# Start-up loading of the token-mixer weights: division of the DMAs between the Activation and SP queues, their semaphores, and the order of the weight preparation on ScalarE and GpSimd

A Trainium2 kernel in raw Bass, reviewed for correctness before it was run.

## The reference

~~~python
import numpy as np
import jax
import jax.numpy as jnp
def _softmax(x, axis=-1):
    return jax.nn.softmax(x, axis=axis)
def _gelu(x):
    return jax.nn.gelu(x, approximate=True)
def _silu(x):
    return jax.nn.silu(x)
def _sigmoid(x):
    return jax.nn.sigmoid(x)
def _layernorm(x, axis=-1, eps=1e-05):
    m = jnp.mean(x, axis=axis, keepdims=True)
    v = jnp.var(x, axis=axis, keepdims=True)
    return (x - m) / jnp.sqrt(v + eps)
def _scatter_add(tgt, idx, src, axis=0):
    return tgt.at[idx].add(src)
def _segment_sum(src, seg, n):
    return jax.ops.segment_sum(src, seg, n)
kernel_name = 'mk_vit_tower_d1_tok_img256_r4_666a66'
def setup_inputs(seed: int=0):
    np.random.seed(seed)
    _w = jnp.asarray
    def _rec_inputs():
        import jax
        import jax.numpy as jnp
        _rk = jax.random.key(seed)
        x = -0.000202321 + 1.00025 * jax.random.normal(jax.random.fold_in(_rk, 1), (8, 64, 56, 56), jnp.float32)
        return x
    x = _rec_inputs()
    def _L0_tok_setup():
        import jax, jax.numpy as jnp
        import numpy as np
        B, C, H, W = (8, 64, 56, 56)
        K = 3
        def _unfold3x3(x):
            b, c, h, w = x.shape
            xp = jnp.pad(x, ((0, 0), (0, 0), (1, 1), (1, 1)))
            patches = jnp.stack([xp[:, :, i:i + h, j:j + w] for i in range(K) for j in range(K)], axis=2)
            return patches.reshape(b, c * K * K, h * w).transpose(0, 2, 1)
        key = jax.random.key(seed)
        ks = jax.random.split(key, 8)
        d = C * K * K
        s1 = 1.0 / np.sqrt(d)
        s2 = 1.0 / np.sqrt(C)
        return {'x': jax.random.normal(ks[0], (B, C, H, W), jnp.float32), 'W1': jax.random.uniform(ks[1], (d, C), jnp.float32, -s1, s1), 'b1': jax.random.uniform(ks[2], (C,), jnp.float32, -s1, s1), 'W2': jax.random.uniform(ks[3], (C, d), jnp.float32, -s2, s2), 'b2': jax.random.uniform(ks[4], (d,), jnp.float32, -s2, s2), 'W3': jax.random.uniform(ks[5], (d, C), jnp.float32, -s1, s1), 'b3': jax.random.uniform(ks[6], (C,), jnp.float32, -s1, s1)}
    _L0_tok_all = _L0_tok_setup()
    _L0_tok_in = {k: v for k, v in _L0_tok_all.items() if k in ('W1', 'b1', 'W2', 'b2', 'W3', 'b3')}
    del _L0_tok_all
    def _L0_attn_setup():
        import jax, jax.numpy as jnp
        import numpy as np
        import math
        B_SZ, L_SEQ, IN_DIM, D_MODEL, OUT_DIM = (8, 1024, 64, 128, 64)
        RMIN, RMAX = (0.8, 0.99)
        def _reference_tuple_inner(inputs, nu_log, theta_log, gamma_log, B_re, B_im, C_re, C_im, D):
            skip = jnp.einsum('blh,dh->bld', inputs, D)
            L = inputs.shape[1]
            A = jnp.exp(jax.lax.complex(-jnp.exp(nu_log), jnp.exp(theta_log)))
            Bc = jax.lax.complex(B_re, B_im) * jnp.exp(gamma_log)[:, None]
            u = jnp.einsum('blh,dh->bld', inputs.astype(jnp.complex64), Bc)
            H = A[:, None] ** jnp.arange(L)
            n = 2 * L
            h_f = jnp.fft.fft(H, n=n, axis=1)
            u_f = jnp.fft.fft(u, n=n, axis=1)
            x = jnp.fft.ifft(u_f * h_f.T, axis=1)[:, :L]
            y = jnp.einsum('blh,nh->bln', x, jax.lax.complex(C_re, C_im)).real + skip
            return (x, y)
        key = jax.random.key(seed)
        ks = jax.random.split(key, 9)
        inputs = jax.random.normal(ks[0], (B_SZ, L_SEQ, IN_DIM), dtype=jnp.float32)
        u1 = jax.random.uniform(ks[1], (D_MODEL,), dtype=jnp.float32)
        u2 = jax.random.uniform(ks[2], (D_MODEL,), dtype=jnp.float32)
        nu_log = jnp.log(-0.5 * jnp.log(u1 * (RMAX + RMIN) * (RMAX - RMIN) + RMIN ** 2))
        theta_log = jnp.log(2 * math.pi * u2)
        gamma_log = jnp.sqrt(1.0 - jnp.exp(-jnp.exp(nu_log)) ** 2)
        B_re = jax.random.uniform(ks[3], (D_MODEL, IN_DIM), dtype=jnp.float32) / math.sqrt(2 * IN_DIM)
        B_im = jax.random.uniform(ks[4], (D_MODEL, IN_DIM), dtype=jnp.float32) / math.sqrt(2 * IN_DIM)
        C_re = jax.random.uniform(ks[5], (OUT_DIM, D_MODEL), dtype=jnp.float32) / math.sqrt(D_MODEL)
        C_im = jax.random.uniform(ks[6], (OUT_DIM, D_MODEL), dtype=jnp.float32) / math.sqrt(D_MODEL)
        D = jax.random.uniform(ks[7], (OUT_DIM, IN_DIM), dtype=jnp.float32) / math.sqrt(IN_DIM)
        return {'inputs': inputs, 'nu_log': nu_log, 'theta_log': theta_log, 'gamma_log': gamma_log, 'B_re': B_re, 'B_im': B_im, 'C_re': C_re, 'C_im': C_im, 'D': D}
    _L0_attn_all = _L0_attn_setup()
    _L0_attn_in = {k: v for k, v in _L0_attn_all.items() if k in ('nu_log', 'theta_log', 'gamma_log', 'B_re', 'B_im', 'C_re', 'C_im', 'D')}
    del _L0_attn_all
    def _L0_ffn_setup():
        import jax, jax.numpy as jnp
        import numpy as np
        BN_EPS = 0.001
        def _bn(h, g, b, m, v):
            return g * (h - m) * jax.lax.rsqrt(v + BN_EPS) + b
        key = jax.random.key(seed)
        ks = jax.random.split(key, 8)
        B, F, Df = (64, 64, 64)
        E, H, D = (8, 64, 64)
        s1 = 1.0 / np.sqrt(Df)
        s2 = 1.0 / np.sqrt(H)
        return {'x': jax.random.normal(ks[0], (B, F, Df), jnp.float32), 'Wr': jax.random.normal(ks[1], (Df, E), jnp.float32) * s1, 'br': jnp.zeros((E,), jnp.float32), 'W1': jax.random.normal(ks[2], (E, Df, H), jnp.float32) * s1, 'b1': jnp.zeros((E, H), jnp.float32), 'g1': jnp.ones((E, H), jnp.float32), 'be1': jnp.zeros((E, H), jnp.float32), 'm1': jnp.zeros((E, H), jnp.float32), 'v1': jnp.ones((E, H), jnp.float32), 'W2': jax.random.normal(ks[3], (E, H, H), jnp.float32) * s2, 'b2': jnp.zeros((E, H), jnp.float32), 'g2': jnp.ones((E, H), jnp.float32), 'be2': jnp.zeros((E, H), jnp.float32), 'm2': jnp.zeros((E, H), jnp.float32), 'v2': jnp.ones((E, H), jnp.float32), 'Wo': jax.random.normal(ks[4], (E, H, D), jnp.float32) * s2, 'bo': jnp.zeros((E, D), jnp.float32)}
    _L0_ffn_all = _L0_ffn_setup()
    _L0_ffn_in = {k: v for k, v in _L0_ffn_all.items() if k in ('Wr', 'br', 'W1', 'b1', 'g1', 'be1', 'm1', 'v1', 'W2', 'b2', 'g2', 'be2', 'm2', 'v2', 'Wo', 'bo')}
    del _L0_ffn_all
    return {'x': x, 'L0_tok_W1': _L0_tok_in['W1'], 'L0_tok_b1': _L0_tok_in['b1'], 'L0_tok_W2': _L0_tok_in['W2'], 'L0_tok_b2': _L0_tok_in['b2'], 'L0_tok_W3': _L0_tok_in['W3'], 'L0_tok_b3': _L0_tok_in['b3'], 'L0_attn_nu_log': _L0_attn_in['nu_log'], 'L0_attn_theta_log': _L0_attn_in['theta_log'], 'L0_attn_gamma_log': _L0_attn_in['gamma_log'], 'L0_attn_B_re': _L0_attn_in['B_re'], 'L0_attn_B_im': _L0_attn_in['B_im'], 'L0_attn_C_re': _L0_attn_in['C_re'], 'L0_attn_C_im': _L0_attn_in['C_im'], 'L0_attn_D': _L0_attn_in['D'], 'L0_ffn_Wr': _L0_ffn_in['Wr'], 'L0_ffn_br': _L0_ffn_in['br'], 'L0_ffn_W1': _L0_ffn_in['W1'], 'L0_ffn_b1': _L0_ffn_in['b1'], 'L0_ffn_g1': _L0_ffn_in['g1'], 'L0_ffn_be1': _L0_ffn_in['be1'], 'L0_ffn_m1': _L0_ffn_in['m1'], 'L0_ffn_v1': _L0_ffn_in['v1'], 'L0_ffn_W2': _L0_ffn_in['W2'], 'L0_ffn_b2': _L0_ffn_in['b2'], 'L0_ffn_g2': _L0_ffn_in['g2'], 'L0_ffn_be2': _L0_ffn_in['be2'], 'L0_ffn_m2': _L0_ffn_in['m2'], 'L0_ffn_v2': _L0_ffn_in['v2'], 'L0_ffn_Wo': _L0_ffn_in['Wo'], 'L0_ffn_bo': _L0_ffn_in['bo']}
def reference(x, L0_tok_W1, L0_tok_b1, L0_tok_W2, L0_tok_b2, L0_tok_W3, L0_tok_b3, L0_attn_nu_log, L0_attn_theta_log, L0_attn_gamma_log, L0_attn_B_re, L0_attn_B_im, L0_attn_C_re, L0_attn_C_im, L0_attn_D, L0_ffn_Wr, L0_ffn_br, L0_ffn_W1, L0_ffn_b1, L0_ffn_g1, L0_ffn_be1, L0_ffn_m1, L0_ffn_v1, L0_ffn_W2, L0_ffn_b2, L0_ffn_g2, L0_ffn_be2, L0_ffn_m2, L0_ffn_v2, L0_ffn_Wo, L0_ffn_bo):
    import jax
    import jax.numpy as jnp
    def _L0_tok_ref(x, W1, b1, W2, b2, W3, b3):
        import jax, jax.numpy as jnp
        import numpy as np
        B, C, H, W = (8, 64, 56, 56)
        K = 3
        def _unfold3x3(x):
            b, c, h, w = x.shape
            xp = jnp.pad(x, ((0, 0), (0, 0), (1, 1), (1, 1)))
            patches = jnp.stack([xp[:, :, i:i + h, j:j + w] for i in range(K) for j in range(K)], axis=2)
            return patches.reshape(b, c * K * K, h * w).transpose(0, 2, 1)
        t = _unfold3x3(x)
        h1 = jax.nn.relu(jnp.einsum('bld,dc->blc', t, W1) + b1)
        s = jax.nn.sigmoid(jnp.einsum('blc,cd->bld', h1, W2) + b2)
        out = jnp.einsum('bld,dc->blc', t * s, W3) + b3
        return out
    def _L0_attn_ref(inputs, nu_log, theta_log, gamma_log, B_re, B_im, C_re, C_im, D):
        import jax, jax.numpy as jnp
        import numpy as np
        import math
        B_SZ, L_SEQ, IN_DIM, D_MODEL, OUT_DIM = (8, 1024, 64, 128, 64)
        RMIN, RMAX = (0.8, 0.99)
        def _reference_tuple_inner(inputs, nu_log, theta_log, gamma_log, B_re, B_im, C_re, C_im, D):
            skip = jnp.einsum('blh,dh->bld', inputs, D)
            L = inputs.shape[1]
            A = jnp.exp(jax.lax.complex(-jnp.exp(nu_log), jnp.exp(theta_log)))
            Bc = jax.lax.complex(B_re, B_im) * jnp.exp(gamma_log)[:, None]
            u = jnp.einsum('blh,dh->bld', inputs.astype(jnp.complex64), Bc)
            H = A[:, None] ** jnp.arange(L)
            n = 2 * L
            h_f = jnp.fft.fft(H, n=n, axis=1)
            u_f = jnp.fft.fft(u, n=n, axis=1)
            x = jnp.fft.ifft(u_f * h_f.T, axis=1)[:, :L]
            y = jnp.einsum('blh,nh->bln', x, jax.lax.complex(C_re, C_im)).real + skip
            return (x, y)
        return _reference_tuple_inner(inputs, nu_log, theta_log, gamma_log, B_re, B_im, C_re, C_im, D)[1]
    def _L0_ffn_ref(x, Wr, br, W1, b1, g1, be1, m1, v1, W2, b2, g2, be2, m2, v2, Wo, bo):
        import jax, jax.numpy as jnp
        import numpy as np
        BN_EPS = 0.001
        def _bn(h, g, b, m, v):
            return g * (h - m) * jax.lax.rsqrt(v + BN_EPS) + b
        feat = jnp.mean(x, axis=0)
        w = jax.nn.softmax(feat @ Wr + br, axis=-1)
        h = jnp.einsum('bfd,edh->bfeh', x, W1) + b1
        h = jax.nn.relu(_bn(h, g1, be1, m1, v1))
        h = jnp.einsum('bfeh,ehk->bfek', h, W2) + b2
        h = jax.nn.relu(_bn(h, g2, be2, m2, v2))
        y = jnp.einsum('bfeh,ehd->bfed', h, Wo) + bo
        return jnp.einsum('bfed,fe->bfd', y, w)
    h = _L0_tok_ref(x, L0_tok_W1, L0_tok_b1, L0_tok_W2, L0_tok_b2, L0_tok_W3, L0_tok_b3)
    h = h + _L0_attn_ref(_layernorm(h, axis=-1), L0_attn_nu_log, L0_attn_theta_log, L0_attn_gamma_log, L0_attn_B_re, L0_attn_B_im, L0_attn_C_re, L0_attn_C_im, L0_attn_D)
    h = h + _L0_ffn_ref(_layernorm(h, axis=-1), L0_ffn_Wr, L0_ffn_br, L0_ffn_W1, L0_ffn_b1, L0_ffn_g1, L0_ffn_be1, L0_ffn_m1, L0_ffn_v1, L0_ffn_W2, L0_ffn_b2, L0_ffn_g2, L0_ffn_be2, L0_ffn_m2, L0_ffn_v2, L0_ffn_Wo, L0_ffn_bo)
    return h
_drawn_inputs = setup_inputs
def setup_inputs(seed=0):
    import zlib
    import numpy as np
    out = dict(_drawn_inputs(seed))
    spreads = {'L0_ffn_br': (0.0, 0.1),
     'L0_ffn_b1': (0.0, 0.328),
     'L0_ffn_g1': (1.0, 0.2),
     'L0_ffn_be1': (0.0, 0.312),
     'L0_ffn_m1': (0.0, 0.332),
     'L0_ffn_v1': (1.0, 0.555),
     'L0_ffn_b2': (0.0, 0.1),
     'L0_ffn_g2': (1.0, 0.2),
     'L0_ffn_be2': (0.0, 0.1),
     'L0_ffn_m2': (0.0, 0.1),
     'L0_ffn_v2': (1.0, 0.6),
     'L0_ffn_bo': (0.0, 0.1)}
    factors = {'L0_tok_b1': 8.0}
    for name, (base, spread) in spreads.items():
        noise = np.random.default_rng([zlib.crc32(name.encode()), seed]).standard_normal(out[name].shape)
        drawn = base * np.exp(spread * noise) if base else spread * noise
        out[name] = jnp.asarray(drawn.astype(out[name].dtype))
    for name, factor in factors.items():
        out[name] = (out[name] * factor).astype(out[name].dtype)
    return out
~~~

## The kernel before

This version passed the check below.

Parts that the change does not touch are left out, as marked.

~~~python
from contextlib import ExitStack
import concourse.bass as bass
from concourse import mybir
F32 = mybir.dt.float32
F32R = mybir.dt.float32r
I32 = mybir.dt.int32
ALU = mybir.AluOpType
ACT = mybir.ActivationFunctionType
AX_X = mybir.AxisListType.X
NB, C, HH, WW = 8, 64, 56, 56
PAIRS = HH // 2
TOK = NB * WW
TAPS = 9
NS = 128
T = 4
J = WW // T
BJ = NB * J
CH = 2 * J
NE = 8
NQ = NE // 2
LN_EPS = 1e-5
BN_EPS = 1e-3
FULL = 6
LAST = 5
GBANKS = 4
TURN_BACK_AT = 1
FILLS = 20
S_TILES = [("s", k) for k in range(9)]
L_TILES = [("l1", 0), ("l1", 1)]
for _k in range(8):
    if _k + 2 < 8:
        L_TILES.append(("l1", _k + 2))
    L_TILES.append(("l2", _k))
G_TILES = S_TILES + L_TILES
NG = len(G_TILES)
LAG = {"s": 1, "l1": 4, "l2": 4}
PER = {"s": 9, "l1": 8, "l2": 8}
CONST_AT = {"ident": (128, 0, 128), "center": (128, 128, 128), "emask": (32, 256, 8), "ehalf": (32, 264, 128),
            "pmask": (32, 392, 2), "dup8": (8, 394, 32)}
CONST_COLUMNS = 426
# ... lines 41 to 64 left out
def after(eng, sem, step, per=1, n=None):
    if valid(step):
        eng.wait_ge(sem, per * step + (per if n is None else n))
def middle(ap, axis, n):
    v = ap.unsqueeze(axis)
# ... lines 70 to 72 left out
def build(nc, d, out):
    with ExitStack() as ctx:
        def sb(name, shape, dt=F32):
            return ctx.enter_context(nc.sbuf_tensor(name, shape, dt))
        def sem(name):
            return ctx.enter_context(nc.semaphore(name))
        bank = [ctx.enter_context(nc.psum_tensor(f"bank{i}", [128, 512], F32)) for i in range(8)]
        B_HO, B_FY, B_T, B_M = 4, 5, 6, 7
        consts = sb("consts", [128, CONST_COLUMNS])
        def constant(name):
            rows, at, columns = CONST_AT[name]
            return consts[0:rows, at:at + columns]
        ident, center, emask, ehalf, pmask, dup8 = (constant(n) for n in CONST_AT)
        ehalf_r = sb("ehalf_r", [32, 128], F32R)
        w_conv = sb("w_conv", [128, 4, 128])
        w_convC = sb("w_convC", [128, 2, C])
        w_conv_hi = sb("w_conv_hi", [128, 3, 128], F32R)
        w_conv_lo = sb("w_conv_lo", [128, 3, 128], F32R)
        b1col = sb("b1col", [128, 1])
        w2raw = sb("w2raw", [128, C * TAPS])
        w_gate = sb("w_gate", [128, 8, 128])
        w_gate_hi = sb("w_gate_hi", [128, 8, 128], F32R)
        w_gate_lo = sb("w_gate_lo", [128, 8, 128], F32R)
        w_gateB = sb("w_gateB", [128, 128])
        b2raw = sb("b2raw", [128, TAPS])
        b2col = sb("b2col", [128, 9])
        w_mixA = sb("w_mixA", [128, 8, C])
        w_mixB = sb("w_mixB", [128, 128])
        b3col = sb("b3col", [128, 1])
        logs = sb("logs", [128, 3])
        exps = sb("exps", [128, 3])
        mags = sb("mags", [128, 2])
# ... lines 105 to 150 left out
        h1s = sb("h1s", [128, 2, 2, TOK], F32R)
        gate = sb("gate", [128, 4, TOK])
        gated = sb("gated", [128, 4, TOK])
        h = sb("h", [128, 2, TOK])
# ... lines 155 to 168 left out
        h2 = sb("h2", [128, 2, TOK])
        fsum = sb("fsum", [128, WW])
        lmax = sb("lmax", [WW, 2])
        lsub = sb("lsub", [WW, 16])
        lexp = sb("lexp", [WW, 16])
        lsum = sb("lsum", [WW, 2])
        lrec = sb("lrec", [WW, 2])
        wfull = sb("wfull", [WW, 16])
        wtok = sb("wtok", [128, 32])
        wmask = sb("wmask", [32, 8, WW], F32R)
        wts = sb("wts", [32, WW])
        csts = sb("csts", [128, WW])
        h2c = sb("h2c", [128, TOK])
        wbs = sb("wbs", [128, 8, WW])
        z1 = sb("z1", [128, 4, TOK])
        z2 = sb("z2", [128, 4, TOK])
        fin = sb("fin", [128, TOK])
        ostage = sb("ostage", [BJ, 2, 2, T * C])
        (consts_in, tok_in, ssm_in, ffn_in, logs_in, pads_zeroed, gate_assembled, tok_high, tok_weights, exps_ready, angles_ready, trig_ready, g_ready,
         win_turned, ct_turned, ct_ready, lag_made, ssm_weights, bnvar_ready, bnpow_ready,
         pcol_made, adiag_ready, arow_made, c2m_ready, cst_made, ffn_weights, dve_chain, x_split, xlo_ready,
         h1hi_ready, h1s_ready, wfull_ready, whi_ready, csts_ready, h2c_ready) = [sem(n) for n in (
             "consts_in", "tok_in", "ssm_in", "ffn_in", "logs_in", "pads_zeroed", "gate_assembled", "tok_high", "tok_weights", "exps_ready", "angles_ready", "trig_ready",
             "g_ready", "win_turned", "ct_turned", "ct_ready", "lag_made", "ssm_weights",
             "bnvar_ready", "bnpow_ready", "pcol_made", "adiag_ready", "arow_made", "c2m_ready", "cst_made", "ffn_weights", "dve_chain",
             "x_split", "xlo_ready", "h1hi_ready", "h1s_ready", "wfull_ready", "whi_ready", "csts_ready", "h2c_ready")]
        x_in = [sem("x_in0"), sem("x_in1")]
        stored = [sem("stored0"), sem("stored1")]
        (conv_done, h1_ready, s_done, gate_ready, gated_ready, mix_part, h_ready,
         ft_done, sq_ready, ssum_ready, var_ready, rstd_ready, xnt_ready, bt_done, xn_ready,
         u_done, m_ready, uin_ready, carry_a, carry_b, carry_ready, z_ready, n_ready, st_ready, y_done, h2_ready,
         fsum_ready, rt_done, lmax_ready, lsub_ready, lexp_ready, lsum_ready, lrec_ready, wtok_ready, wt_done, wmask_ready,
         wts_ready, wb_done, wbs_ready, l1_done, z1_ready, l2_done, z2_ready, l3_part, fin_ready,
         ot_done, out_ready) = [sem(n) for n in (
             "conv_done", "h1_ready", "s_done", "gate_ready", "gated_ready", "mix_part", "h_ready",
             "ft_done", "sq_ready", "ssum_ready", "var_ready", "rstd_ready", "xnt_ready", "bt_done", "xn_ready",
             "u_done", "m_ready", "uin_ready", "carry_a", "carry_b", "carry_ready", "z_ready", "n_ready", "st_ready", "y_done",
             "h2_ready", "fsum_ready", "rt_done", "lmax_ready", "lsub_ready", "lexp_ready", "lsum_ready", "lrec_ready", "wtok_ready",
             "wt_done", "wmask_ready", "wts_ready", "wb_done", "wbs_ready", "l1_done", "z1_ready", "l2_done",
             "z2_ready", "l3_part", "fin_ready", "ot_done", "out_ready")]
        ft_done = [ft_done, sem("ft_done2")]
        sq_ready = [sq_ready, sem("sq_ready2")]
        ssum_ready = [ssum_ready, sem("ssum_ready2")]
        var_ready = [var_ready, sem("var_ready2")]
        rstd_ready = [rstd_ready, sem("rstd_ready2")]
        xnt_ready = [xnt_ready, sem("xnt_ready2")]
        bt_done = [bt_done, sem("bt_done2")]
        xn_ready = [xn_ready, sem("xn_ready2")]
        xhi_ready = [sem("xhi_ready"), sem("xhi_ready2")]
        x_rows = d["x"].rearrange("b c (p q) w -> q p c b w", q=2)
        o_rows = out.rearrange("b (p q j t) c -> q p b j (t c)", q=2, j=J, t=T)
        w1v = d["L0_tok_W1"].rearrange("(c ki kj) n -> c ki kj n", ki=3, kj=3)
        w3v = d["L0_tok_W3"].rearrange("(c ki kj) n -> c ki kj n", ki=3, kj=3)
        halves = (slice(0, 64), slice(64, 128))
        other = (halves[1], halves[0])
        def gate_input(k, r):
            if k < 6:
                return xa[:, r, :, k // 2:k // 2 + WW]
            return xc[:, k - 6, r] if k < 8 else xb[:, r]
        loads = {"consts": 1, "tok": 20, "logs": 3, "ssm": 0, "ffn": 0}
        def twice(src, axis=0):
            return middle(src, axis, 2)
        block = ctx.enter_context(nc.Block())
        def x_arrived(eng, s, q):
            eng.wait_ge(x_in[q], 64 * s + (128 - 64 * q))
        @block.sync
        def _(sp):
            def load_x(s, q):
                if not valid(s):
                    return
                if not (isinstance(s, int) and s < 2):
                    after(sp, conv_done, s - 2)
                    after(sp, gated_ready, s - 2, 9)
                below = xz_view() if isinstance(s, int) and s == PAIRS - 1 else x_rows[0][s + 1]
                above = xz_view() if isinstance(s, int) and s == 0 else x_rows[1][s - 1]
                for half in range(2):
                    sp.dma_start(xa[halves[half], q, :, 1:WW + 1], x_rows[half][s]).then_inc(x_in[q], 16)
                    sp.dma_start(xb[halves[half], q, :, 0:WW - 1], (below, above)[half][:, :, 1:WW]).then_inc(x_in[q], 16)
                for par, row in ((0, above), (1, below)):
                    sp.dma_start(xc[0:64, par, q, :, 1:WW], row[:, :, 0:WW - 1]).then_inc(x_in[q], 16)
                    sp.dma_start(xc[64:128, par, q], row).then_inc(x_in[q], 16)
            def xz_view():
                return d["zeros"].rearrange("c (b w) -> c b w", b=NB)
            def ld(group, dst, src):
                loads[group] += 1
                sp.dma_start(dst, src).then_inc({"ssm": ssm_in, "ffn": ffn_in}[group], 16)
            for k, n in enumerate(("nu_log", "theta_log", "gamma_log")):
                sp.dma_start(logs[:, k:k + 1], d[f"L0_attn_{n}"].rearrange("(c k) -> c k", k=1)).then_inc(logs_in, 16)
            for k, n in enumerate(("re", "im")):
                ld("ssm", c_raw[:, k, :], d[f"L0_attn_C_{n}"])
                ld("ssm", b_raw[:, k], twice(d[f"L0_attn_B_{n}"], 1))
            ld("ssm", d_raw[:], twice(d["L0_attn_D"], 1))
            for s in range(2):
                load_x(s, s)
            for k, n in enumerate(("b1", "m1", "be1", "b2", "m2", "be2", "g1", "g2", "v1", "v2")):
                ld("ffn", praw[NQ * k:NQ * k + NQ, :], d[f"L0_ffn_{n}"].rearrange("(q e) h -> q (e h)", e=2))
            for hf in halves:
                ld("ffn", w_l1[hf, :].rearrange("p (e h) -> p e h", e=NE), d["L0_ffn_W1"].rearrange("e d h -> d e h"))
            ld("ffn", wr_raw[:], twice(d["L0_ffn_Wr"]))
            w2v = d["L0_ffn_W2"].rearrange("(q e) h k -> e h q k", e=2)
            for e in range(2):
                ld("ffn", w_l2[halves[e], :, halves[e]], w2v[e])
            ld("ffn", w_l3[:], d["L0_ffn_Wo"].rearrange("(q e) h k -> (e h) q k", e=2))
            ld("ffn", bo_raw[:], d["L0_ffn_bo"])
            ld("ffn", br_row[:], twice(d["L0_ffn_br"].rearrange("(o e) -> o e", o=1), 1))
            def store(s, q):
                if valid(s):
                    after(sp, out_ready, s)
                    for par in range(2):
                        sp.dma_start(o_rows[par][s], ostage[:, q, par, :]).then_inc(stored[q], 16)
            def body_io(it, q):
                s = it + 1
                if not isinstance(s, int) or s >= 2:
                    load_x(s, (q + 1) % 2)
                store(it - 5, (q + 1) % 2)
            for it in range(FULL):
                body_io(it, it % 2)
            with sp.Fori(0, (PAIRS - FULL) // 2 - 1) as i:
                for k in range(2):
                    body_io(2 * i + (FULL + k), (FULL + k) % 2)
            for it in range(PAIRS - 2, PAIRS + LAST + 1):
                body_io(it, it % 2)
            for q in range(2):
                sp.wait_ge(stored[q], 16 * PAIRS)
        @block.gpsimd
        def _(pool):
            fills = [(xa[:, :, :, 0:1], 0.0), (xa[:, :, :, WW + 1:WW + 2], 0.0), (xb[:, :, :, WW - 1:WW], 0.0),
                     (xc[0:64, :, :, :, 0:1], 0.0), (w_conv[0:64, 3, 0:64], 0.0), (w_conv[64:128, 3, 64:128], 0.0),
                     (w_mixB[0:64, 0:64], 0.0), (w_mixB[64:128, 64:128], 0.0), (w_gateB[0:64, 0:64], 0.0),
                     (w_gateB[64:128, 64:128], 0.0), (w_l2[0:64, :, 64:128], 0.0), (ones_row[:], 1.0), (onesq[:], 1.0),
                     (w_l2[64:128, :, 0:64], 0.0), (c2m[:], 0.0), (wtok[:], 0.0), (w_rt[:], 0.0),
                     (u[:], 0.0), (halfpow[:], -0.5), (bnhalf[:], -0.5)]
            assert len(fills) == FILLS
            for k, (tile, value) in enumerate(fills):
                nc.gpsimd.memset(tile, value).then_inc(pads_zeroed, 1)
                pool.wait_ge(pads_zeroed, k + 1)
            pool.wait_ge(tok_in, 16 * loads["tok"])
            nc.gpsimd.tensor_scalar(w_mixB[:], w_mixB[:], 0.5, None, ALU.mult).then_inc(tok_weights, 1)
            nc.gpsimd.tensor_scalar(w_mixA[:], w_mixA[:], 0.5, None, ALU.mult).then_inc(tok_weights, 1)
            pool.wait_ge(tok_high, 1)
            nc.gpsimd.tensor_tensor(w_conv_lo[:], w_conv[:, 0:3], w_conv_hi[:].bitcast(F32), ALU.subtract)\
                .then_inc(tok_weights, 1)
            nc.gpsimd.tensor_tensor(w_gate_lo[:], w_gate[:], w_gate_hi[:].bitcast(F32), ALU.subtract)\
                .then_inc(tok_weights, 1)
            def batch_norms():
                pool.wait_ge(bnvar_ready, 1)
                nc.gpsimd.tensor_tensor(acol[:].rearrange("p a q -> p (a q)"),
                                        acol[:].rearrange("p a q -> p (a q)"), bnhalf[:], ALU.pow).then_inc(bnpow_ready, 1)
            def body(it, q):
                c, b, y, dd = it, it - 2, it - 3, it - 4
                if valid(b):
                    after(pool, var_ready[0], b)
                    after(pool, xnt_ready[0], b - 1)
                    nc.gpsimd.tensor_tensor(rstd[:, 0, :], varr[:, 0, :], halfpow[:], ALU.pow).then_inc(rstd_ready[0], 1)
                if valid(c):
                    after(pool, x_split, c)
                    nc.gpsimd.tensor_tensor(xa_lo[:], xa[:, q], xa_hi[:].bitcast(F32), ALU.subtract).then_inc(xlo_ready, 1)
                if valid(y):
                    after(pool, var_ready[1], y)
                    after(pool, xnt_ready[1], y - 1)
                    nc.gpsimd.tensor_tensor(rstd[:, 1, :], varr[:, 1, :], halfpow[:], ALU.pow).then_inc(rstd_ready[1], 1)
                if valid(b):
                    after(pool, m_ready, b, 2)
                    after(pool, z_ready, b - 1)
                    nc.gpsimd.tensor_tensor(u[:, 0:NB, 1:], m_cos[:, 0:NB], m_sin[:, NB:], ALU.add).then_inc(uin_ready, 1)
                    nc.gpsimd.tensor_tensor(u[:, NB:, 1:], m_cos[:, NB:], m_sin[:, 0:NB], ALU.subtract).then_inc(uin_ready, 1)
                    after(pool, n_ready, b, 2)
                    after(pool, y_done, b - 1)
                    nc.gpsimd.tensor_tensor(xst[:, 0:NB], n_cos[:, 0:NB], n_sin[:, NB:], ALU.subtract).then_inc(st_ready, 1)
                    nc.gpsimd.tensor_tensor(xst[:, NB:], n_cos[:, NB:], n_sin[:, 0:NB], ALU.add).then_inc(st_ready, 1)
                if valid(dd):
                    after(pool, csts_ready, dd)
                    after(pool, h2_ready, dd)
                    after(pool, fin_ready, dd - 1)
                    nc.gpsimd.tensor_tensor(h2c[:].rearrange("p (b w) -> p b w", b=NB),
                                            h2[:, q, :].rearrange("p (b w) -> p b w", b=NB), middle(csts[:], 1, NB),
                                            ALU.add).then_inc(h2c_ready, 1)
            drive(pool, body, {3: batch_norms})
        @block.scalar
        def _(act):
            tok_loads = []
            def ld(dst, src):
                tok_loads.append(act.dma_start(dst, src).then_inc(tok_in, 16))
            act.dma_start(consts[:], d["consts"]).then_inc(consts_in, 16)
            ld(w2raw[:], twice(d["L0_tok_W2"]))
            ld(b2raw[:], twice(d["L0_tok_b2"].rearrange("(c k) -> c k", k=TAPS)))
            ld(b1col[:], twice(d["L0_tok_b1"].rearrange("(c k) -> c k", k=1)))
            ld(b3col[:], twice(d["L0_tok_b3"].rearrange("(c k) -> c k", k=1)))
            for half, col, ki in ((0, 0, 1), (0, 1, 0), (1, 0, 2), (1, 1, 1)):
                ld(w_conv[halves[half], 0:3, halves[col]], w1v[:, ki])
                ld(w_mixA[:, 0:6].rearrange("p (kj k) n -> p k kj n", k=2)[halves[half], col], w3v[:, ki])
            for par, ki in ((0, 0), (1, 2)):
                ld(w_convC[:, par], w1v[:, ki, 0:2].rearrange("c kj n -> kj c n"))
                ld(w_mixA[:, 6 + par], w3v[:, ki, 0:2].rearrange("c kj n -> kj c n"))
                ld(w_conv[other[par], 3, halves[par]], w1v[:, ki, 2])
                ld(w_mixB[other[par], halves[par]], w3v[:, ki, 2])
            assert len(tok_loads) == loads["tok"]
            act.wait_ge(angles_ready, 1)
            nc.scalar.activation(trig[:], ang[:, 3, :], ACT.Sin).then_inc(trig_ready, 1)
            act.wait_ge(pads_zeroed, FILLS)
            act.wait_ge(tok_in, 16 * loads["tok"])
            w2t = w2raw[:].rearrange("p (c ki kj) -> p ki kj c", ki=3, kj=3)
            b2t = b2raw[:].rearrange("p (ki kj) -> p ki kj", ki=3)
            wg = w_gate[:, 0:6].rearrange("p (kj k) n -> p k kj n", k=2)
            b2o = b2col[:, 0:6].rearrange("p (kj k) -> p k kj", k=2)
            for par, col, ki in ((0, 0, 1), (0, 1, 2), (1, 0, 0), (1, 1, 1)):
                nc.scalar.copy(wg[:, par, :, halves[col]], w2t[:, ki])
                nc.scalar.activation(b2o[halves[col], par], b2t[halves[col], ki], ACT.Copy, scale=0.5)
            for par, ki in ((0, 0), (1, 2)):
                for kj in range(2):
                    nc.scalar.copy(w_gate[:, 6 + par, halves[kj]], w2t[:, ki, kj])
                    nc.scalar.activation(b2col[halves[kj], 6 + par:7 + par], b2t[halves[kj], ki, kj:kj + 1], ACT.Copy,
                                         scale=0.5)
                nc.scalar.activation(b2col[other[par], 8:9], b2t[other[par], ki, 2:3], ACT.Copy, scale=0.5)
                nc.scalar.copy(w_gateB[halves[par], other[par]], w2t[halves[par], ki, 2]).then_inc(gate_assembled, 1)
            act.wait_ge(gate_assembled, 2)
            nc.scalar.copy(w_conv_hi[:], w_conv[:, 0:3])
            nc.scalar.copy(w_gate_hi[:], w_gate[:]).then_inc(tok_high, 1)
            def square(ln, s, q):
                if valid(s):
                    after(act, ft_done[ln], s)
                    after(act, ssum_ready[ln], s - 1)
                    nc.scalar.activation(sq[:, ln, :], bank[B_T][0:BJ, :], ACT.Square).then_inc(sq_ready[ln], 1)
            def turned_back(ln, s, q, dst):
                if valid(s):
                    after(act, bt_done[ln], s)
                    for par in range(2):
                        v = bank[B_M][halves[par], 0:TOK].rearrange("p (t g) -> p g t", t=T)
                        nc.scalar.copy(dst[halves[par], q, par, :].rearrange("p (g t) -> p g t", t=T), v)\
                            .then_inc(xhi_ready[ln], 1)
            def body(it, q):
                c, a, b, y, dd, f = it, it - 1, it - 2, it - 3, it - 4, it - 5
                r = (q + 1) % 2
                def tanh(k):
                    if valid(a):
                        after(act, s_done, a, 9, k + 1)
                        after(act, gated_ready, a if k >= 4 else a - 1, 9, k - 3 if k >= 4 else k + 6)
                        g = bank[g_bank(q, k)][:, 0:TOK]
                        nc.scalar.activation(gate[:, k % 4, :], g, ACT.Tanh, bias=b2col[:, k:k + 1], scale=0.5)\
                            .then_inc(gate_ready, 1)
                tanh(0)
                tanh(1)
                if valid(dd):
                    after(act, lsub_ready, dd)
                    after(act, lsum_ready, dd - 1)
                    nc.scalar.activation(lexp[:], lsub[:], ACT.Exp).then_inc(lexp_ready, 1)
                square(0, b, q)
                tanh(2)
                tanh(3)
                if valid(f):
                    after(act, ot_done, f)
                    if valid(f - 2):
                        act.wait_ge(stored[r], 32 * (((f - 2) if isinstance(f, int) else f - 2) // 2) + 32) \
                            if isinstance(f, int) else act.wait_ge(stored[r], 16 * (f - 2) + (32 if r == 0 else 16))
                    nc.scalar.copy(ostage[:, r].rearrange("p q (t c) -> p t q c", t=T),
                                   bank[B_FY][0:BJ, :].rearrange("p (t q c) -> p t q c", t=T, q=2)).then_inc(out_ready, 1)
                tanh(4)
                if valid(dd):
                    after(act, wb_done, dd)
                    after(act, z2_ready, dd - 1, 8)
                    nc.scalar.copy(wbs[:], bank[B_M][:, 0:TOK].rearrange("p (q x) -> p q x", q=8)).then_inc(wbs_ready, 1)
                    after(act, h2c_ready, dd - 1)
                    nc.scalar.copy(csts[:], bank[B_M][:, TOK:TOK + WW]).then_inc(csts_ready, 1)
                tanh(5)
                tanh(6)
                if valid(b):
                    after(act, y_done, b - 2)
                turned_back(0, b, q, xn1)
                square(1, y, r)
                tanh(7)
                tanh(8)
                if valid(c):
                    after(act, conv_done, c)
                    after(act, s_done, c - 2, 9)
                    for par in range(2):
                        nc.scalar.activation(h1s[halves[par], q, par, :], bank[B_FY][halves[par], 0:TOK], ACT.Relu,
                                             bias=b1col[halves[par], 0:1]).then_inc(h1hi_ready, 1)
                    nc.scalar.activation(h1[:, q, :], bank[B_FY][:, 0:TOK], ACT.Relu, bias=b1col[:, 0:1]).then_inc(h1_ready, 1)
                if valid(a):
                    after(act, mix_part, a, 9)
                    after(act, h2_ready, a - 2)
                    nc.scalar.activation(h[:, r, :], bank[B_HO][:, 0:TOK], ACT.Identity, bias=b3col[:, 0:1]).then_inc(h_ready, 1)
                for k in range(8):
                    if k == TURN_BACK_AT + 2 and valid(y):
                        after(act, l1_done, y - 2, 8)
                        turned_back(1, y, r, xn2)
                    if valid(dd):
                        after(act, l1_done, dd, 8, k + 1)
                        after(act, l2_done, dd if k >= 4 else dd - 1, 8, k - 3 if k >= 4 else k + 5)
                        g = bank[g_bank(q, G_TILES.index(("l1", k)))][:, 0:TOK]
                        nc.scalar.activation(z1[:, k % 4, :], g, ACT.Relu, bias=c1col[:, k // 2:k // 2 + 1])\
                            .then_inc(z1_ready, 1)
            drive(act, body, {4: lambda: act.wait_ge(ffn_weights, 1)})
        @block.vector
        def _(dve):
# ... lines 464 to 468 left out
            V = nc.vector
            def exp_of(dst, x, width):
                n, p, sc = small[:, 0:width], small[:, 8:8 + width], small_i[:, 0:width]
                red = small[:, 16:16 + width]
                link(V.tensor_scalar(n, x, 1.4426950408889634, MAGIC, ALU.mult, ALU.add))
                link(V.tensor_scalar(n, n, MAGIC, None, ALU.subtract))
                link(V.tensor_scalar(n, n, -126.0, 127.0, ALU.max, ALU.min))
                link(V.scalar_tensor_tensor(red, n, -0.693145751953125, x, ALU.mult, ALU.add))
# ... lines 477 to 481 left out
                link(V.tensor_scalar(sc, n, 127.0, 8388608.0, ALU.add, ALU.mult))
                link(V.tensor_tensor(dst, p, sc.bitcast(F32), ALU.mult))
            TWO_PI_HI, TWO_PI_LO, MAGIC = 6.28125, 0.0019353071795864769, 12582912.0
            dve.wait_ge(logs_in, 16 * loads["logs"])
            exp_of(exps[:], logs[:], 3)
            V.tensor_copy(ang[:, 0, 0:1], exps[:, 1:2])
            link(V.tensor_scalar(ang[:, 0, 1:2], exps[:, 1:2], 1.5707963267948966, None, ALU.add))
            link(V.tensor_scalar(ang[:, 1, :], ang[:, 0, :], 0.15915494309189535, MAGIC, ALU.mult, ALU.add))
            link(V.tensor_scalar(ang[:, 1, :], ang[:, 1, :], MAGIC, None, ALU.subtract))
            link(V.scalar_tensor_tensor(ang[:, 2, :], ang[:, 1, :], -TWO_PI_HI, ang[:, 0, :], ALU.mult, ALU.add))
            link(V.scalar_tensor_tensor(ang[:, 3, :], ang[:, 1, :], -TWO_PI_LO, ang[:, 2, :], ALU.mult, ALU.add))
            V.tensor_scalar(ang[:, 3, :], ang[:, 3, :], 3.1415925, -3.1415925, ALU.min, ALU.max).then_inc(angles_ready, 1)
            V.tensor_scalar(small[:, 24:25], exps[:, 0:1], -1.0, None, ALU.mult)
            link(V.tensor_scalar(small[:, 25:26], exps[:, 0:1], -float(T), None, ALU.mult))
            exp_of(mags[:], small[:, 24:26], 2)
            dve.wait_ge(ssm_in, 16 * loads["ssm"])
            dve.wait_ge(pads_zeroed, FILLS)
            dve.wait_ge(trig_ready, 1)
            def first_term(at, x, s, w):
                return V.tensor_scalar(powers[:, 0:x.shape[1], at:at + w], x, s[0], None, ALU.mult)
            def second_term(dst, at, x, s, w):
                V.scalar_tensor_tensor(dst[:, 0], x[:, 1], s[2], powers[:, 0, at:at + w], ALU.mult, ALU.add)
                ins = V.scalar_tensor_tensor(dst[:, 1], x[:, 0], s[1], powers[:, 1, at:at + w], ALU.mult, ALU.add)
                if dst.shape[1] == 3:
                    ins = V.scalar_tensor_tensor(dst[:, 2], x[:, 0], s[2], powers[:, 2, at:at + w], ALU.mult, ALU.add)
                return ins
            def column(numbers, k):
# ... lines 509 to 522 left out
            for m in range(1, 8):
# ... lines 524 to 536 left out
                if m >= 3:
                    for c, other_c, si in ((0, 1, s[2]), (1, 0, s[1])):
                        dst = rot[:, c, 1 + n:1 + n + w]
                        ins = V.scalar_tensor_tensor(dst, rot[:, other_c, 1:1 + w], si, dst, ALU.mult, ALU.add)
                if m == 3:
                    V.tensor_copy(rot[:, 0, 0:1], stepper[:, 0, 2:3])
# ... lines 543 to 549 left out
            for k in range(1, T):
                for c, si in ((0, 2), (1, 1)):
                    ins = V.scalar_tensor_tensor(g_in[:, k, c], g_in[:, 0, 1 - c], lam[:, si, k:k + 1], g_in[:, k, c],
                                                 ALU.mult, ALU.add)
            ins.then_inc(g_ready, 1)
            dve.wait_ge(ct_turned, 1)
            V.tensor_copy(ct[:, 0, :], bank[2][:, 0:C])
# ... lines 557 to 572 left out
            for k in range(T):
                V.tensor_tensor(w_in_lo[:, :, T - 1 - k], turned[k], w_in_hi[:, :, T - 1 - k].bitcast(F32), ALU.subtract)
            dve.wait_ge(lag_made, 1)
            V.tensor_copy(w_lag[:], bank[3][:, 0:T * C].rearrange("p (k c) -> p k c", k=T)).then_inc(ssm_weights, 1)
            def split(hi, lo, w):
                link(V.tensor_copy(hi, w))
                return V.tensor_tensor(lo, w, hi.bitcast(F32), ALU.subtract)
            def expert_weights():
                dve.wait_ge(ffn_in, 16 * loads["ffn"])
                dve.wait_ge(pcol_made, 1)
                link(V.tensor_copy(pcol[:].rearrange("p a q -> p (a q)"), bank[0][:, 0:40]))
                V.tensor_scalar(acol[:], pcol[:, 8:10], BN_EPS, None, ALU.add).then_inc(bnvar_ready, 1)
                dve.wait_ge(bnpow_ready, 1)
                link(V.tensor_tensor(acol[:], acol[:], pcol[:, 6:8], ALU.mult))
                dve.wait_ge(consts_in, 16 * loads["consts"])
                for k in range(2 * NQ):
                    V.tensor_scalar(adiag[:, k, :], ident, acol[:, k // NQ, k % NQ:k % NQ + 1], None, ALU.mult)
# ... lines 590 to 629 left out
            def body(it, q):
                c, a, b, y, dd, f = it, it - 1, it - 2, it - 3, it - 4, it - 5
                r = (q + 1) % 2
                def gating(k):
                    if valid(a):
                        after(dve, gate_ready, a, 9, k + 1)
                        after(dve, mix_part, a if k >= 4 else a - 1, 9, k - 3 if k >= 4 else k + 6)
                        V.scalar_tensor_tensor(gated[:, k % 4, :].rearrange("p (b w) -> p b w", b=NB),
                                               gate[:, k % 4, :].rearrange("p (b w) -> p b w", b=NB), 1.0, gate_input(k, r),
                                               ALU.add, ALU.mult).then_inc(gated_ready, 1)
                def low_parts(ln, s, buf, dst):
                    if valid(s):
                        for par in range(2):
                            after(dve, xhi_ready[ln], s, 2, par + 1)
                            v = bank[B_M][halves[par], 0:TOK].rearrange("p (t g) -> p g t", t=T)
                            hi, lo = (dst[hf, buf, par, :].rearrange("p (g t) -> p g t", t=T) for hf in (halves[par], other[par]))
                            V.tensor_tensor(lo, v, hi.bitcast(F32), ALU.subtract).then_inc(xn_ready[ln], 1)
                def softmax_max():
                    if valid(dd):
# ... lines 649 to 673 left out
                def weights_low():
                    if valid(dd):
                        after(dve, whi_ready, dd)
                        V.tensor_tensor(wtok[0:WW, 16:32], wfull[:], wtok[0:WW, 0:16], ALU.subtract).then_inc(wtok_ready, 1)
                def split_rows():
                    if valid(c):
# ... lines 680 to 720 left out
                if valid(c):
                    after(dve, h1_ready, c)
                    for par in range(2):
                        after(dve, h1hi_ready, c, 2, par + 1)
                        V.tensor_tensor(h1s[other[par], q, par, :], h1[halves[par], q, :],
                                        h1s[halves[par], q, par, :].bitcast(F32), ALU.subtract).then_inc(h1s_ready, 1)
                def expert(k):
                    if valid(dd):
# ... lines 729 to 736 left out
                if valid(b):
# ... lines 738 to 740 left out
                    for dst, tr in ((m_cos, 0), (m_sin, 1)):
                        V.tensor_tensor(dst[:], src, middle(rot[:, tr, 1:1 + CH], 1, 2 * NB), ALU.mult).then_inc(m_ready, 1)
                    if not (isinstance(b, int) and b == 0):
                        zl = z[:, :, CH:CH + 1].rearrange("p (k b) o -> p k (b o)", k=2)
# ... lines 745 to 780 left out
        def _(pe):
            def mm(dst, lhsT, rhs, start=True, stop=True):
                return nc.tensor.matmul(dst, lhsT, rhs, start=start, stop=stop, skip_group_check=True)
            pe.wait_ge(consts_in, 16 * loads["consts"])
            pe.wait_ge(ssm_in, 16 * loads["ssm"])
            for c in range(2):
                ins = nc.tensor.transpose(bank[2][:, C * c:C * c + C], c_raw[:, c, :], ident[0:C, 0:C])
            ins.then_inc(ct_turned, 1)
            pe.wait_ge(g_ready, 1)
            for k in range(T):
                for c in range(2):
# ... lines 792 to 802 left out
            ins.then_inc(lag_made, 1)
            pe.wait_ge(tok_weights, 4)
            pe.wait_ge(ssm_weights, 1)
            def expert_weights():
                after(pe, gate_ready, 1, 9)
                pe.wait_ge(ffn_in, 16 * loads["ffn"])
                nc.tensor.transpose(bank[0][:, 0:40], praw[:], ident[0:40, 0:40]).then_inc(pcol_made, 1)
                pe.wait_ge(adiag_ready, 1)
# ... lines 811 to 822 left out
            def body(it, q):
# ... lines 824 to 837 left out
                def mix_product(k):
# ... lines 839 to 845 left out
                    ins.then_inc(mix_part, 1)
                def turn(ln, s, src):
                    if not valid(s):
                        return
# ... lines 850 to 915 left out
                def conv_outer():
                    if valid(c):
                        for par in range(2):
                            mm(bank[B_FY][halves[par], 0:TOK], w_convC[:, par, :], xc[:, par, q], False, False)
                        mm(bank[B_FY][:, 0:TOK], w_conv[:, 3, :], xb[:, q], False, True).then_inc(conv_done, 1)
                logits()
                gate_product(0)
# ... lines 923 to 1001 left out
_INS = ["x", "L0_tok_W1", "L0_tok_b1", "L0_tok_W2", "L0_tok_b2", "L0_tok_W3", "L0_tok_b3",
# ... lines 1003 to 1020 left out
def kernel(**inputs):
# ... lines 1022 to 1029 left out
    for name, a in given.items():
        arrays[f"in_{name}_dram"] = a
        d[name] = nc.dram_tensor(f"in_{name}_dram", a.shape, _mybir.dt.from_np(a.dtype), kind="ExternalInput").ap()
    out = nc.dram_tensor("out_0_dram", (NB, HH * WW, C), F32, kind="ExternalOutput").ap()
# ... lines 1034 to 1037 left out
~~~

## The change

The start-up should no longer hold the gate weights until every token weight has landed. The W2, b2, b1 and b3 loads stay on the Activation queue under a new semaphore `gate_in`. The W1 and W3 loads move to the SP queue under `tok_in`, with the first x load placed between them. ScalarE and GpSimd then prepare the gate weights first and the convolution and mix weights as they arrive.

~~~diff
--- before.py
+++ after.py
@@ -183,13 +183,13 @@
         z1 = sb("z1", [128, 4, TOK])
         z2 = sb("z2", [128, 4, TOK])
         fin = sb("fin", [128, TOK])
         ostage = sb("ostage", [BJ, 2, 2, T * C])
-        (consts_in, tok_in, ssm_in, ffn_in, logs_in, pads_zeroed, gate_assembled, tok_high, tok_weights, exps_ready, angles_ready, trig_ready, g_ready,
+        (consts_in, tok_in, ssm_in, ffn_in, logs_in, gate_in, pads_zeroed, gate_assembled, tok_high, tok_weights, exps_ready, angles_ready, trig_ready, g_ready,
          win_turned, ct_turned, ct_ready, lag_made, ssm_weights, bnvar_ready, bnpow_ready,
          pcol_made, adiag_ready, arow_made, c2m_ready, cst_made, ffn_weights, dve_chain, x_split, xlo_ready,
          h1hi_ready, h1s_ready, wfull_ready, whi_ready, csts_ready, h2c_ready) = [sem(n) for n in (
-             "consts_in", "tok_in", "ssm_in", "ffn_in", "logs_in", "pads_zeroed", "gate_assembled", "tok_high", "tok_weights", "exps_ready", "angles_ready", "trig_ready",
+             "consts_in", "tok_in", "ssm_in", "ffn_in", "logs_in", "gate_in", "pads_zeroed", "gate_assembled", "tok_high", "tok_weights", "exps_ready", "angles_ready", "trig_ready",
              "g_ready", "win_turned", "ct_turned", "ct_ready", "lag_made", "ssm_weights",
              "bnvar_ready", "bnpow_ready", "pcol_made", "adiag_ready", "arow_made", "c2m_ready", "cst_made", "ffn_weights", "dve_chain",
              "x_split", "xlo_ready", "h1hi_ready", "h1s_ready", "wfull_ready", "whi_ready", "csts_ready", "h2c_ready")]
         x_in = [sem("x_in0"), sem("x_in1")]
@@ -224,9 +224,9 @@
         def gate_input(k, r):
             if k < 6:
                 return xa[:, r, :, k // 2:k // 2 + WW]
             return xc[:, k - 6, r] if k < 8 else xb[:, r]
-        loads = {"consts": 1, "tok": 20, "logs": 3, "ssm": 0, "ffn": 0}
+        loads = {"consts": 1, "gate": 4, "tok": 0, "logs": 3, "ssm": 0, "ffn": 0}
         def twice(src, axis=0):
             return middle(src, axis, 2)
         block = ctx.enter_context(nc.Block())
         def x_arrived(eng, s, q):
@@ -250,17 +250,29 @@
             def xz_view():
                 return d["zeros"].rearrange("c (b w) -> c b w", b=NB)
             def ld(group, dst, src):
                 loads[group] += 1
-                sp.dma_start(dst, src).then_inc({"ssm": ssm_in, "ffn": ffn_in}[group], 16)
+                sp.dma_start(dst, src).then_inc({"tok": tok_in, "ssm": ssm_in, "ffn": ffn_in}[group], 16)
             for k, n in enumerate(("nu_log", "theta_log", "gamma_log")):
                 sp.dma_start(logs[:, k:k + 1], d[f"L0_attn_{n}"].rearrange("(c k) -> c k", k=1)).then_inc(logs_in, 16)
             for k, n in enumerate(("re", "im")):
                 ld("ssm", c_raw[:, k, :], d[f"L0_attn_C_{n}"])
                 ld("ssm", b_raw[:, k], twice(d[f"L0_attn_B_{n}"], 1))
             ld("ssm", d_raw[:], twice(d["L0_attn_D"], 1))
-            for s in range(2):
-                load_x(s, s)
+            for w, src in (("conv", w1v), ("mix", w3v)):
+                for half, col, ki in ((0, 0, 1), (0, 1, 0), (1, 0, 2), (1, 1, 1)):
+                    if w == "conv":
+                        dst = w_conv[halves[half], 0:3, halves[col]]
+                    else:
+                        dst = w_mixA[:, 0:6].rearrange("p (kj k) n -> p k kj n", k=2)[halves[half], col]
+                    ld("tok", dst, src[:, ki])
+                for par, ki in ((0, 0), (1, 2)):
+                    ld("tok", w_convC[:, par] if w == "conv" else w_mixA[:, 6 + par],
+                       src[:, ki, 0:2].rearrange("c kj n -> kj c n"))
+                    ld("tok", (w_conv[:, 3] if w == "conv" else w_mixB)[other[par], halves[par]], src[:, ki, 2])
+                if w == "conv":
+                    load_x(0, 0)
+            load_x(1, 1)
             for k, n in enumerate(("b1", "m1", "be1", "b2", "m2", "be2", "g1", "g2", "v1", "v2")):
                 ld("ffn", praw[NQ * k:NQ * k + NQ, :], d[f"L0_ffn_{n}"].rearrange("(q e) h -> q (e h)", e=2))
             for hf in halves:
                 ld("ffn", w_l1[hf, :].rearrange("p (e h) -> p e h", e=NE), d["L0_ffn_W1"].rearrange("e d h -> d e h"))
@@ -301,16 +313,17 @@
             assert len(fills) == FILLS
             for k, (tile, value) in enumerate(fills):
                 nc.gpsimd.memset(tile, value).then_inc(pads_zeroed, 1)
                 pool.wait_ge(pads_zeroed, k + 1)
+            pool.wait_ge(tok_high, 1)
+            nc.gpsimd.tensor_tensor(w_gate_lo[:], w_gate[:], w_gate_hi[:].bitcast(F32), ALU.subtract)\
+                .then_inc(tok_weights, 1)
             pool.wait_ge(tok_in, 16 * loads["tok"])
             nc.gpsimd.tensor_scalar(w_mixB[:], w_mixB[:], 0.5, None, ALU.mult).then_inc(tok_weights, 1)
-            nc.gpsimd.tensor_scalar(w_mixA[:], w_mixA[:], 0.5, None, ALU.mult).then_inc(tok_weights, 1)
-            pool.wait_ge(tok_high, 1)
+            pool.wait_ge(tok_high, 2)
             nc.gpsimd.tensor_tensor(w_conv_lo[:], w_conv[:, 0:3], w_conv_hi[:].bitcast(F32), ALU.subtract)\
                 .then_inc(tok_weights, 1)
-            nc.gpsimd.tensor_tensor(w_gate_lo[:], w_gate[:], w_gate_hi[:].bitcast(F32), ALU.subtract)\
-                .then_inc(tok_weights, 1)
+            nc.gpsimd.tensor_scalar(w_mixA[:], w_mixA[:], 0.5, None, ALU.mult).then_inc(tok_weights, 1)
             def batch_norms():
                 pool.wait_ge(bnvar_ready, 1)
                 nc.gpsimd.tensor_tensor(acol[:].rearrange("p a q -> p (a q)"),
                                         acol[:].rearrange("p a q -> p (a q)"), bnhalf[:], ALU.pow).then_inc(bnpow_ready, 1)
@@ -345,29 +358,17 @@
                                             ALU.add).then_inc(h2c_ready, 1)
             drive(pool, body, {3: batch_norms})
         @block.scalar
         def _(act):
-            tok_loads = []
-            def ld(dst, src):
-                tok_loads.append(act.dma_start(dst, src).then_inc(tok_in, 16))
             act.dma_start(consts[:], d["consts"]).then_inc(consts_in, 16)
-            ld(w2raw[:], twice(d["L0_tok_W2"]))
-            ld(b2raw[:], twice(d["L0_tok_b2"].rearrange("(c k) -> c k", k=TAPS)))
-            ld(b1col[:], twice(d["L0_tok_b1"].rearrange("(c k) -> c k", k=1)))
-            ld(b3col[:], twice(d["L0_tok_b3"].rearrange("(c k) -> c k", k=1)))
-            for half, col, ki in ((0, 0, 1), (0, 1, 0), (1, 0, 2), (1, 1, 1)):
-                ld(w_conv[halves[half], 0:3, halves[col]], w1v[:, ki])
-                ld(w_mixA[:, 0:6].rearrange("p (kj k) n -> p k kj n", k=2)[halves[half], col], w3v[:, ki])
-            for par, ki in ((0, 0), (1, 2)):
-                ld(w_convC[:, par], w1v[:, ki, 0:2].rearrange("c kj n -> kj c n"))
-                ld(w_mixA[:, 6 + par], w3v[:, ki, 0:2].rearrange("c kj n -> kj c n"))
-                ld(w_conv[other[par], 3, halves[par]], w1v[:, ki, 2])
-                ld(w_mixB[other[par], halves[par]], w3v[:, ki, 2])
-            assert len(tok_loads) == loads["tok"]
+            act.dma_start(w2raw[:], twice(d["L0_tok_W2"])).then_inc(gate_in, 16)
+            act.dma_start(b2raw[:], twice(d["L0_tok_b2"].rearrange("(c k) -> c k", k=TAPS))).then_inc(gate_in, 16)
+            act.dma_start(b1col[:], twice(d["L0_tok_b1"].rearrange("(c k) -> c k", k=1))).then_inc(gate_in, 16)
+            act.dma_start(b3col[:], twice(d["L0_tok_b3"].rearrange("(c k) -> c k", k=1))).then_inc(gate_in, 16)
             act.wait_ge(angles_ready, 1)
             nc.scalar.activation(trig[:], ang[:, 3, :], ACT.Sin).then_inc(trig_ready, 1)
             act.wait_ge(pads_zeroed, FILLS)
-            act.wait_ge(tok_in, 16 * loads["tok"])
+            act.wait_ge(gate_in, 16 * loads["gate"])
             w2t = w2raw[:].rearrange("p (c ki kj) -> p ki kj c", ki=3, kj=3)
             b2t = b2raw[:].rearrange("p (ki kj) -> p ki kj", ki=3)
             wg = w_gate[:, 0:6].rearrange("p (kj k) n -> p k kj n", k=2)
             b2o = b2col[:, 0:6].rearrange("p (kj k) -> p k kj", k=2)
@@ -381,10 +382,11 @@
                                          scale=0.5)
                 nc.scalar.activation(b2col[other[par], 8:9], b2t[other[par], ki, 2:3], ACT.Copy, scale=0.5)
                 nc.scalar.copy(w_gateB[halves[par], other[par]], w2t[halves[par], ki, 2]).then_inc(gate_assembled, 1)
             act.wait_ge(gate_assembled, 2)
-            nc.scalar.copy(w_conv_hi[:], w_conv[:, 0:3])
             nc.scalar.copy(w_gate_hi[:], w_gate[:]).then_inc(tok_high, 1)
+            act.wait_ge(tok_in, 16 * loads["tok"])
+            nc.scalar.copy(w_conv_hi[:], w_conv[:, 0:3]).then_inc(tok_high, 1)
             def square(ln, s, q):
                 if valid(s):
                     after(act, ft_done[ln], s)
                     after(act, ssum_ready[ln], s - 1)
~~~

## The check

The check is the build for the chip, then a run in the instruction-level simulator with its race detector on. The run must end, and the outputs must be finite and agree with the reference within bounds. The ways it can end:

A. it passes
B. a data race: two accesses to the same memory (SBUF, PSUM or DRAM) that nothing orders, a PSUM bank conflict among them
C. a semaphore race: a wait that different increments can meet, or an increment or clear that is not ordered with a wait and can change what the wait sees
D. deadlock or hang: instructions wait on each other for ever, whether the build finds the cycle, the simulator stops, or the run times out
E. NaN or inf turns up in an output or on the way
F. wrong values: finite, but they differ from the reference by more than the check allows
G. a read of memory that was never written or still holds another tile's data, or an access out of bounds
H. the build refuses the kernel: no space, an operand or instruction that the hardware rules do not allow, or a check of the builder such as low-precision accumulation
I. the chip stops the program with an error

## The review, before the run

**Counts on `tok_in`.** The SP loop runs over two weights. Each issues four block loads, then two loads for each of two parities, so 8 per weight and 16 in all. `loads["tok"]` now starts at 0 and `ld` raises it. Both waits, `16 * loads["tok"]` on GpSimd and on ScalarE, are therefore 256, which is every increment that exists.

This depends on the sync block being traced before the gpsimd and scalar blocks. It stands first in the source. The vector and tensor blocks already took `loads["ssm"]` and `loads["ffn"]` from it in the version that passed. The old constant 20, with its later assert in the scalar block, also fits tracing in source order. If GpSimd were traced first, its wait would be for 0 and would race. This is the place that deserves the least trust.

**Counts on `gate_in`.** Four DMAs give 64, and `16 * loads["gate"]` is 64. `b1col` and `b3col` now sit under this semaphore. Their visible readers are ScalarE biases, all after the wait. The name was added at the same position in both tuples, so no other semaphore shifts.

**`tok_high`.** It had one increment and now has two, both from ScalarE in program order. The first is on the `w_gate_hi` copy, the second on the `w_conv_hi` copy after the `tok_in` wait. GpSimd waits for 1 before `w_gate_lo` and for 2 before `w_conv_lo`. A count of 1 can only mean the gate copy.

**`tok_weights`.** There are still four increments: `w_gate_lo`, `w_mixB`, `w_conv_lo`, `w_mixA`. `pe.wait_ge(tok_weights, 4)` waits for all of them, so their new order does not matter. Everything TensorE reads is covered:
- `w_convC` and `w_conv[:, 3]` go through `tok_in` and GpSimd's wait on it.
- `w_conv_hi` goes through `tok_high` at 2.
- `w_gate_hi` and `w_gateB` go through `gate_assembled` at 2 and `tok_high` at 1.

**Reads on GpSimd and ScalarE.** `w_gate_lo` now precedes the `tok_in` wait, but it reads only `w_gate` and `w_gate_hi`. Both are built by ScalarE from `w2raw`, which is under `gate_in`. `w_conv_lo`, `w_mixA` and `w_mixB` come after the `tok_in` wait. The `w_conv_hi` copy moved behind the same wait on ScalarE, so it reads landed data.

**Memsets against DMAs.** GpSimd zeroes `w_conv[0:64, 3, 0:64]` and `w_conv[64:128, 3, 64:128]`. The DMAs write `[other[par], halves[par]]`, the two opposite quadrants. `w_mixB` follows the same pattern. The regions are disjoint, as before.

**Deadlock.** SP issues every start-up load without a wait, since `load_x(0, 0)` and `load_x(1, 1)` skip the `after` calls for `s < 2`. VectorE needs only `logs_in` to produce `angles_ready`. ScalarE then needs `pads_zeroed`, which GpSimd completes before it waits on `tok_high`. ScalarE raises `tok_high` to 1 without anything further from GpSimd. The second step needs only SP's DMAs. There is no cycle.

**x loads.** Each `load_x` still makes 8 increments of 16, so `64 * s + (128 - 64 * q)` gives 128 for s=0,q=0 and 128 for s=1,q=1. Moving the calls apart does not change these counts. `xz_view` is defined before its first call.

**Shapes and layout.** `w_conv[:, 3][other[par], halves[par]]` is a 64×64 slice of an access pattern, the same bytes as the old `w_conv[other[par], 3, halves[par]]`. The block, `w_convC` and `w_mixA` destinations and sources are the old expressions with `src` for `w1v` or `w3v`. The (half, col, ki) and (par, ki) tables are unchanged.

**Queue rules.** The moved DMAs are plain fp32 copies with 64-element contiguous runs. The Trainium skill's page "DMA: Bandwidth & Descriptors" puts SP and Activation DMAs on the same hardware descriptor path, so no operand rule changes. The order of landing between DMAs does not matter, because each wait is for the full total.

**Numerics.** The arithmetic and the 0.5 scalings are the same, each applied once.

Chances: A 94%, B 2%, C 1%, D 1%, E 0.3%, F 0.6%, G 0.5%, H 0.5%, I 0.1%.

Forecast: A.

## The result

The version passed the check.

## Which parts matter

Each of these was run through the same check:

- the change without its part at lines 261 to 312 (from `for s in range(2):`) of the kernel before: read memory that it had not written, or went out of bounds ("RuntimeError: Attempt to read data for sbuf tensor w_mixB (id: 21) accessed memory that's partially uninitialized")
- the change without its part at lines 349 to 365 (from `tok_loads = []`) of the kernel before: was refused by the build ("AssertionError:  /   line 1048, in kernel: build(nc, d, out) /   line 360, in build: @block.scalar")

## Why

The version passed with the race detector on, so it showed no unordered access at the places below.

**The total behind `tok_in`.** `loads["tok"]` now starts at 0 and `ld` raises it while the SP block is built. The loop `for w, src in (("conv", w1v), ("mix", w3v))` makes 4 + 2·2 = 8 loads per weight, 16 in all, so 256 on the semaphore. GpSimd and ScalarE both wait for `16 * loads["tok"]`, which is right only if the SP block is traced first.

The run without the part at lines 349 to 365 supports that order. That part still held `assert len(tok_loads) == loads["tok"]`, and the build stopped with an AssertionError under `@block.scalar`. The trace passes through the decorator line, so the body runs where it is decorated, and `@block.sync` stands earlier. The 20 old loads against a count of 16 explain the failure. The message prints no values, so that pairing is inferred.

**Who supplies the W1 and W3 weights.** The run without the part at lines 261 to 312 had neither the SP loads nor the old Activation loads. `loads["tok"]` stayed 0, so the wait on `tok_in` held nothing back. With GpSimd's old order, `w_mixB` is read right after that wait. The memsets fill only `w_mixB[0:64, 0:64]` and `w_mixB[64:128, 64:128]`. The other two quadrants come from DMA, hence "partially uninitialized".

That part also covers the GpSimd reordering, which was therefore never left out by itself.

**`tok_high` in two steps.** ScalarE increments it after the `w_gate_hi` copy. It increments it again after `act.wait_ge(tok_in, 16 * loads["tok"])` and the `w_conv_hi` copy. GpSimd waits for 1 before `w_gate_lo` and for 2 before `w_conv_lo`.

Each count names one state, because both increments come from one engine in order. Had the second wait stayed at 1, `w_conv_lo` could have read `w_conv_hi` before it was written (not run).

**The early gate work.** `w_gate`, `b2col` and `w_gateB` are built from `w2raw` and `b2raw`, which are under `gate_in`: 4 loads, 64, and a wait for 16·4 = 64. `w_gate_lo` may therefore precede GpSimd's `tok_in` wait. Leaving the `w_conv_hi` copy in its old place, ahead of the new `tok_in` wait, would have read `w_conv` before its loads were known to have landed (not run).

**TensorE's gate.** `pe.wait_ge(tok_weights, 4)` still equals the number of increments, so the new order of `w_gate_lo`, `w_mixB`, `w_conv_lo` and `w_mixA` does not matter. `w_convC` and `w_conv[:, 3]` are not touched by GpSimd after the memsets. They are covered because three of the four increments follow the `tok_in` wait.

**No cycle.** GpSimd finishes the 20 memsets before its first `tok_high` wait. ScalarE needs `pads_zeroed`, `angles_ready` and `gate_in` to raise `tok_high` to 1, then only SP's loads to raise it to 2. SP issues those without waiting, because `load_x(0, 0)` and `load_x(1, 1)` skip the `after` calls.

**A slip in the counter.** Had the initial 20 been left in place, `ld` would have taken `loads["tok"]` to 36. Both waits would then ask for 576 of 256 and never end (not run).

**Not settled.** No run left out the GpSimd order, the second `tok_high` step or the `gate_in` wait alone. Nothing shown measures whether start-up became shorter.

## On a chip

The pass does not show that the new division of loads shortens start-up on a chip; nothing shown measures it. The skill page "DMA: Bandwidth & Descriptors" says DMAs issued from different engines share the same 16 DMA engines, so the split itself adds no DMA engines; a gain could come from waiting for fewer loads, from issue time or from the changed order of the loads. The same page says completion is not in order per issuing engine, and the waits on `tok_in` and `gate_in` do not rely on such order, since each asks for the full total.

## The review in hindsight

The forecast was right. The deciding step was the count "8 per weight and 16 in all", joined with the dependence on trace order: "This depends on the sync block being traced before the gpsimd and scalar blocks." The review closed that from `loads["ssm"]` and `loads["ffn"]`, which start at 0 and served later blocks in the version that passed. The AssertionError under `@block.scalar` points the same way.

One supporting remark was true but carries little weight. "The old constant 20, with its later assert in the scalar block, also fits tracing in source order" proves little, because a constant with an assert on the block's own list holds under any order of the blocks.

The review also said that a wait for 0 "would race". In the run with no such loads, the wait for 0 ended as a read of unwritten memory. With the loads present but not waited for, the outcome was not run.

## What to carry to other kernels

When loads move from one queue to another, recount each semaphore's increments and check that a total filled in during tracing is complete before any block reads it. A total that stays at 0 makes its wait pass at once, and here the next read met memory that was only partly written. An assert that compares issued loads with the expected total can stop a mismatch between the two at build time, as one run shows; it does not show that each block read the total after it was complete. Waiting for a group's full total also avoids relying on DMA completion order, which the skill page "DMA: Bandwidth & Descriptors" does not promise.
